# A change to a kernel

A Trainium2 kernel in raw Bass. Each change is traced through the code before it is run; then its result is given, and at the end why.

## The inputs

From the reference program:

~~~python
kernel_name = 'mk_gnn_resnorm_d2_gnn_r8_30dd6c'
~~~

The reference program's inputs, by name, type and shape:

~~~text
x: float32 [6250, 128]
src: int32 [106250]
dst: int32 [106250]
edge_attr_3: float32 [106250, 3]
edge_type_4: int32 [106250]
edge_weight: float32 [106250]
L0_gnn_W_up0: float32 [32, 32]
L0_gnn_W_up1: float32 [32, 32]
L0_gnn_mlp_w0: float32 [8, 64]
L0_gnn_mlp_b0: float32 [64]
L0_gnn_mlp_w1: float32 [64, 64]
L0_gnn_mlp_b1: float32 [64]
L0_gnn_mlp_w2: float32 [64, 128]
L0_gnn_mlp_b2: float32 [128]
L0_gnn_W_out0: float32 [64, 32]
L0_gnn_W_out1: float32 [64, 32]
L1_gnn_W1: float32 [4, 256, 128]
L1_gnn_b1: float32 [4, 128]
L1_gnn_W2: float32 [4, 128, 128]
L1_gnn_b2: float32 [4, 128]
L1_gnn_attn_w: float32 [4, 256]
L1_gnn_attn_b: float32 [4]
L1_gnn_w_ih: float32 [384, 128]
L1_gnn_w_hh: float32 [384, 128]
L1_gnn_b_ih: float32 [384]
L1_gnn_b_hh: float32 [384]
L1_gnn_ln_gamma: float32 [128]
L1_gnn_ln_beta: float32 [128]
~~~

## The kernel

This version passes the check below. Parts that the changes do not touch are left out, as marked.

~~~python
import concourse.bass as bass
from concourse import mybir
from concourse.alu_op_type import AluOpType as ALU
from contextlib import ExitStack
P = 128
N = 6250
E = 106250
H = 128
MUL = 32
NB = 8
T = 4
WIN = 32
TPS = 8
PPS = TPS // 2
SLOTS = 4
STEPS = -(-E // (P * TPS))
TILES = STEPS * TPS
LTILES = TILES + 2 * TPS
NT = -(-N // P)
# ... lines 20 to 22 left out
GRP = 7
NG = NT // GRP
PW = H + 1
HID = 64
ECH = 16
SPC = STEPS // (ECH // 2)
HALF = P * TPS // 2
LN_EPS = 1e-5
OUT_OF_RANGE = 1024.0
UN = 2 * P
# ... lines 33 to 50 left out
class Own:
    def __init__(self, eng, sem):
        self.eng, self.sem, self.n = eng, sem, 0
    def did(self, ins):
        self.n += 1
        ins.then_inc(self.sem, 1)
        return self.n
    def then(self, ins):
        self.eng.wait_ge(self.sem, self.did(ins))
class Mem:
    def __init__(self, nc, ctx):
        self.nc, self.ctx = nc, ctx
    def sb(self, name, shape, dt=f32):
        return self.ctx.enter_context(self.nc.sbuf_tensor(name, shape, dt))
    def ps(self, name, shape, dt=f32):
        return self.ctx.enter_context(self.nc.psum_tensor(name, shape, dt))
    def sem(self, name):
        return self.ctx.enter_context(self.nc.semaphore(name))
    def sems(self, name, n):
        return [self.sem(f"{name}{k}") for k in range(n)]
def build(nc, a, out):
    top = ExitStack()
    with top:
        m = Mem(nc, top)
        k = dict(
# ... lines 76 to 80 left out
            typef=m.sb("typef", [P, LTILES]),
            start=m.sb("start", [1, LTILES // 2], i32),
            n_left=m.sb("n_left", [1, 2], i32),
            zero=m.sb("zero", [P, 512]),
            part=m.sb("part", [P, 1]),
# ... lines 86 to 92 stand in the diff
            key_row=nc.dram_tensor("key_row_d", [STEPS + 2, TPS * P], bf16).ap(),
            x1=nc.dram_tensor("x1_d", [NP, H], f32).ap(),
            x1_t=nc.dram_tensor("x1_t_d", [P, CHUNKS * CH * P], f32).ap(),
            p_tab=nc.dram_tensor("p_tab_d", [NP * T, PW], f32).ap(),
            q_tab=nc.dram_tensor("q_tab_d", [CHUNKS * CH * P * T, PW], f32).ap(),
        )
        later = update_weights(nc, m)
        with ExitStack() as until_edges1:
# ... lines 101 to 109 stand in the diff
        leftover1(nc, a, k, dram, later, out)
def layer0_weights(nc, m):
    return dict(
        w0=m.sb("w0", [2 * NB, P]), b0=m.sb("b0", [P, 1]),
        w1=m.sb("w1", [P, P]), b1=m.sb("b1", [P, 1]),
        w2=m.sb("w2", [P, 2 * P]),
        b2=m.sb("b2", [3, 4 * P], bf16), ones=m.sb("ones", [3, P], bf16),
        y=m.sb("y", [P, TILES, 3]),
        dloc=m.sb("dloc0", [P, LTILES]),
# ... lines 119 to 124 stand in the diff
        att_b=m.sb("att_b", [3, T]), w_p=m.sb("w_p", [P, T, PW]),
    )
def update_weights(nc, m):
    return dict(
        w2=m.sb("w2_1", [P, T, H]), b2=m.sb("b2_1", [P, H]), w_ih=m.sb("w_ih", [P, 3 * H]),
# ... lines 130 to 153 left out
def load_later(e, a, w, v, sem):
# ... lines 155 to 168 left out
    pairs += [(w["b2"][WIN * p:WIN * p + T, :], a["b2"]) for p in range(PPS)]
    for to, source in pairs:
        e.dma_start(to, source).then_inc(sem, 16)
    return len(pairs)
def split3(e, own, src, hi, mid, lo, rest):
    own.then(e.tensor_copy(hi, src))
    own.then(e.tensor_tensor(rest, src, hi, ALU.subtract))
# ... lines 176 to 182 stand in the diff
        cols = SPC * HALF
        at = 2 * NACC0
        emb = acc[:, at:at + cols]
        vec = acc[:, at + cols:at + cols + 3 * TILES].rearrange("p (t c) -> p t c", c=3)
        vec2 = acc[:, at + cols + 3 * TILES:at + cols + 6 * TILES].rearrange("p (t c) -> p t c", c=3)
        spans = [slice(lo * HALF, hi * HALF) for lo, hi in ((0, SPC // 2), (SPC // 2, SPC))]
        src_i, dst_i, type_i = (m.sb(n, [P, LTILES], i32) for n in ("src_i", "dst_i", "type_i"))
        start_i = m.sb("start_i", [P, LTILES // 2], i32)
        dstf, hit = (m.sb(n, [P, LTILES]) for n in ("dstf", "hit"))
# ... lines 192 to 195 left out
        p_idx, q_idx = src_i[:].bitcast(u32), dst_i[:].bitcast(u32)
# ... lines 197 to 204 left out
        key_r = acc[0:rows, 2 * row + PPS:keys].bitcast(bf16)
        ld_row, row_ok, row_st = m.sem("ld_row"), m.sem("row_ok"), m.sem("row_st")
        centre_i, centre = m.sb("centre_i", [P, 1], i32), m.sb("centre", [P, 1])
# ... lines 208 to 210 left out
        XT, BANKS = GRP * P, 3
        def in_order(group, chunk):
            for g in range(SLOTS):
                group(g)
            for s in range(SPC):
                chunk(s)
                if s % 2 and SLOTS + s // 2 < NG:
# ... lines 218 to 225 stand in the diff
            "ld_len", "ld_dst", "ld_type", "ld_src", "ld_start", "ld_wide", "ld_vec", "ld_w", "ld_up", "ld_b2"))
        ld_x = m.sems("ld_x", SLOTS)
        up_clear, w_clear, gate = (m.sem(n) for n in ("up_clear", "w_clear", "gate"))
        v_own, s_own, g_own = (m.sem(n) for n in ("v_own", "s_own", "g_own"))
        len_ok, len_st, exp_ok, norm_ok, root_ok, hits_ok, count_ok, idx_ok = (m.sem(n) for n in (
            "len_ok", "len_st", "exp_ok", "norm_ok", "root_ok", "hits_ok", "count_ok", "idx_ok"))
        emb_st, stored, mm_ok, tab_ok = (m.sem(n) for n in ("emb_st", "stored", "mm_ok", "tab_ok"))
        tab_st = m.sems("tab_st", 2)
        wide_mm, row_clear, centre_ok = (m.sem(n) for n in ("wide_mm", "row_clear", "centre_ok"))
        with nc.Block() as block:
            @block.sync
            def _(e):
# ... lines 238 to 240 left out
                for u in range(SLOTS):
                    e.dma_start(w["idx"][:, u, :], a["src"].bitcast(u32)[:, u * TPS:(u + 1) * TPS])\
                        .then_inc(w["idx_in"][u], 16)
# ... lines 244 to 247 left out
                e.dma_start(emb[0:ECH, :], dram["length"]).then_inc(ld_wide, 16)
                e.wait_ge(w_clear, 3)
                for half in range(2):
                    lo, hi = HID * half, HID * (half + 1)
                    e.dma_start(w["w0"][NB * half:NB * (half + 1), lo:hi], a["mlp_w0"]).then_inc(ld_w, 16)
                    e.dma_start(w["w1"][lo:hi, lo:hi], a["mlp_w1"]).then_inc(ld_w, 16)
                    e.dma_start(w["w2"][lo:hi, P * half:P * (half + 1)], a["mlp_w2"]).then_inc(ld_w, 16)
                    e.dma_start(w["b0"][lo:hi, :], a["mlp_b0"]).then_inc(ld_w, 16)
                    e.dma_start(w["b1"][lo:hi, :], a["mlp_b1"]).then_inc(ld_w, 16)
# ... lines 257 to 264 left out
                for n, span in enumerate(spans):
                    e.wait_ge(exp_ok, n + 1)
                    first, steps = span.start // HALF, (span.stop - span.start) // HALF
                    for g in range(ECH // 2):
                        at_step = SPC * g + first
# ... lines 270 to 281 stand in the diff
            def _(e):
# ... lines 283 to 292 left out
                def node_rows(g):
                    e.wait_ge(mm_ok, g + 1)
                    if g + SLOTS < NG:
# ... lines 296 to 298 left out
                    e.activation(tab[:, g % 2], ps_m[:, g % 2, 0:GRP, :], ACT.Copy, scale=float(MUL) ** -0.5)\
                        .then_inc(tab_ok, 1)
                def square(s):
# ... lines 302 to 308 stand in the diff
                e.activation(norm2[:], norm2[:], ACT.Sqrt).then_inc(root_ok, 1)
# ... lines 310 to 315 stand in the diff
                e.memset(w_up[:], 0.0).then_inc(up_clear, 1)
                own.then(e.iota(centre_i[:], pattern=[[0, 1]], base=0, channel_multiplier=1))
                own.then(e.memset(of_row[:], 1.0))
                own.then(e.affine_select(out=of_row[:], in_=of_row[:], compare_op=ALU.is_ge, fill=0.0, base=0,
                                         pattern=[[1, P]], channel_multiplier=-NB))
                e.affine_select(out=of_row[:], in_=of_row[:], compare_op=ALU.is_ge, fill=0.0, base=NB - 1,
                                pattern=[[-1, P]], channel_multiplier=NB).then_inc(row_clear, 1)
# ... lines 323 to 331 left out
                e.memset(w["w0"][:], 0.0).then_inc(w_clear, 1)
                e.memset(w["w1"][:], 0.0).then_inc(w_clear, 1)
# ... lines 334 to 339 left out
                node0_g = dram["node0"].rearrange("(p t) f -> p t f", p=P)
                for g in range(NG):
                    e.wait_ge(tab_ok, g + 1)
                    e.sem_inc(gate, 1)
                    e.dma_start(node0_g[:, g * GRP:(g + 1) * GRP, :], tab[:, g % 2])\
                        .then_inc(tab_st[g % 2], 16)
# ... lines 346 to 352 stand in the diff
            @block.vector
            def _(e):
# ... lines 355 to 357 left out
                own.then(e.tensor_scalar(beyond, length, 1.0, OUT_OF_RANGE, ALU.is_gt, ALU.mult))
                e.scalar_tensor_tensor(length, length, 0.0, beyond, ALU.max, ALU.add).then_inc(len_ok, 1)
                e.wait_ge(g_own, 8)
                own.then(e.tensor_scalar(centre_i[:], centre_i[:], NB - 1, None, ALU.bitwise_and))
                e.tensor_scalar(centre[:], centre_i[:], -1.0, None, ALU.mult).then_inc(centre_ok, 1)
                own.then(e.tensor_scalar(over_i[:], over_i[:], P - SLOTS, None, ALU.bitwise_and))
                own.then(e.tensor_scalar(over_r[:], over_i[:], float(UN // SLOTS), -2.0 * UN, ALU.mult, ALU.add))
# ... lines 365 to 371 stand in the diff
                own.then(e.tensor_copy(startf[:], start_i[:]))
                pairs = "p (g t) -> p g t"
                of_step = startf[:].rearrange("p (j q) -> p j q", q=PPS)[:, :, 0]
                own.then(e.scalar_tensor_tensor(startf[:], past, float(LAST), startf[:], ALU.min, ALU.max))
                own.then(e.tensor_tensor(startf[:], startf[:], hit[:, 0:LTILES // 2], ALU.min))
                own.did(e.tensor_copy(k["start"][:], startf[0:1, :]))
                own.did(e.tensor_tensor(w["dloc"][:].rearrange(pairs, t=TPS), dstf[:].rearrange(pairs, t=TPS),
# ... lines 379 to 385 left out
                own.did(e.tensor_scalar(w["w0"][:], w["w0"][:], float(NB) ** 0.5, None, ALU.mult))
# ... lines 387 to 389 left out
                for r in range(3):
                    own.then(e.tensor_scalar(b2_of[:, r:r + 1], k["part"][0:3, :], float(r), None, ALU.is_equal))
                own.then(e.tensor_scalar(w["b2"][:], b2_parts[0][:], b2_of[:, 0:1], None, ALU.mult))
# ... lines 393 to 398 stand in the diff
                own.then(e.tensor_scalar(norm2[:], norm2[:], 3.0 ** 0.5, None, ALU.mult))
                own.did(e.tensor_tensor(w["y"][:], vec, spread(norm2[:], 2, 3), ALU.mult))
                e.wait_ge(ld_type, 16)
# ... lines 402 to 408 stand in the diff
                                         ALU.max, ALU.min))
# ... lines 410 to 412 left out
                e.scalar_tensor_tensor(key_r, dst_r, float(T), type_r.bitcast(i32), ALU.mult, ALU.add)\
                    .then_inc(row_ok, 1)
                own.did(e.scalar_tensor_tensor(k["key"][:], k["typef"][:], float(WIN), k["dloc"][:],
                                               ALU.mult, ALU.add))
# ... lines 417 to 420 left out
                e.sem_inc(hits_ok, 1)
                own.then(e.scalar_tensor_tensor(k["key"][:], k["key"][:], 1.0, hit[:], ALU.add, ALU.mult))
                own.did(e.tensor_scalar(k["key"][:], k["key"][:], 1.0, None, ALU.subtract))
                e.wait_ge(row_st, 16)
# ... lines 425 to 428 left out
            def _(e):
                def node_rows(g):
                    e.wait_ge(ld_x[g % SLOTS], 16 * (g // SLOTS + 1))
                    if g >= 2:
                        e.wait_ge(tab_ok, g - 1)
                    for t in range(GRP):
                        last = e.matmul(ps_m[:, g % 2, t, :], x_t[g % SLOTS][:, t * P:(t + 1) * P], w_up[:],
                                        start=True, stop=True)
                    last.then_inc(mm_ok, 1)
                def widen(s):
                    if s == 0:
                        e.wait_ge(row_clear, 1)
# ... lines 441 to 450 stand in the diff
    return [e.alloc_register(f"{tag}_start{p}") for p in range(PPS)]
# ... lines 452 to 454 left out
def gather_step(e, idx, table, buf, landed, h):
    for t in range(TPS):
        e.indirect_dma_start(
            out=buf[:, h, t, :], out_offset=None, in_=table,
            in_offset=bass.IndirectOffsetOnAxis(ap=idx[:, h, t:t + 1], axis=0),
        ).then_inc(landed[h], 16)
def gather_loop(e, idx, idx_in, table, buf, landed, used, gate, first=0):
    slots = len(landed)
    with e.Fori(first, STEPS // slots) as i:
        for h in range(slots):
            e.wait_ge(idx_in[h], i * 16 + 16)
            e.sem_inc(gate, 1)
            e.wait_ge(used, i * slots + (h + 1))
            e.sem_inc(gate, 1)
# ... lines 469 to 471 left out
def layer0_mlp3(e, w, h2, ps_w):
    for bank in range(2):
        e.matmul(ps_w[:, 4 * bank:4 * bank + 4, :], w["ones"][:], w["b2"][:], start=True, stop=False)
    for t in range(PPS):
        last = e.matmul(ps_w[:, 2 * t:2 * t + 2, :], h2[:, t * P:(t + 1) * P], w["w2"][:], start=False,
                        stop=t % 2 == 1)
    return last
class Messages:
# ... lines 480 to 494 left out
    def w3_product(self, e, wt):
        return e.tensor_tensor(self.cols[1][:, :, 3, :], wt[:, :, 3, :], self.vy[:, :, 0, :], ALU.mult)
    def by_component(self, e, tile, y):
        for c in range(3):
            last = e.activation(self.cols[1][:, tile, c, :], self.ws[:, tile, :], ACT.Copy, scale=y[:, c:c + 1])
# ... lines 500 to 522 stand in the diff
            m.sem(n + "_0") for n in ("o_mm", "x_ld", "x_used", "own_x", "gate_x", "var_ok", "root_ok", "x1_ok",
                                      "t_mm", "t_ok", "p_mm", "p_even", "p_odd"))
        x1_st, xt_st, p_st, pad_st = (m.sem(n + "_0") for n in ("x1_st", "xt_st", "p_st", "pad_st"))
# ... lines 526 to 532 left out
        ends = [ps_h[:], ps_w[:, 0, 4:8, :].rearrange("p t f -> p (t f)"), ps_x[:],
                ps_w[:, 1, 4:8, :].rearrange("p t f -> p (t f)"), ps_w[:, 0, 0:4, :].rearrange("p t f -> p (t f)"),
                ps_w[:, 1, 0:4, :].rearrange("p t f -> p (t f)")]
        with nc.Block() as block:
            @block.sync
            def _(e):
# ... lines 539 to 546 stand in the diff
                    e.sem_inc(gate_x, 1)
                    e.dma_start(v["x_in"], x_g[:, bass.ds(g * UB, UB), :]).then_inc(x_ld, 16)
                def store_tables(g):
                    e.wait_ge(p_even, g * 2 + 2)
                    e.sem_inc(gate_x, 1)
                    e.wait_ge(p_odd, g * 2 + 3)
                    e.sem_inc(gate_x, 1)
                    e.dma_start(p_g[:, bass.ds(g * UB, UB), :], v["p_buf"]).then_inc(p_st, 16)
                def store_x1(g):
                    e.wait_ge(x1_ok, g + 1)
                    e.sem_inc(gate_x, 1)
                    e.dma_start(x1_g[:, bass.ds(g * UB, UB), :], v["x1"]).then_inc(x1_st, 16)
                def store_x1_t(g):
                    e.wait_ge(t_ok, g + 1)
                    e.sem_inc(gate_x, 1)
# ... lines 562 to 569 stand in the diff
                        if before and u == 1:
                            store_tables(i - (LAG + 1))
                        if unit and u == 2:
                            if not last:
                                load_x(i - (LAG - 1))
                            store_x1(i - LAG)
# ... lines 576 to 582 stand in the diff
                for s in (x1_st, xt_st, p_st):
                    e.sem_inc(s, 16)
# ... lines 585 to 597 left out
                for t in range(END):
                    e.wait_ge(p_even, 2 * UNITS + 1 + t)
                    e.wait_ge(p_odd, 2 * UNITS + 2 + t)
# ... lines 601 to 618 stand in the diff
                                                    .rearrange("p t c -> p (t c)"))
                    return last
                CLEAR = (T * NACC - v["end"]) // (LAG * SLOTS)
                assert CLEAR * LAG * SLOTS == T * NACC - v["end"]
                def clear_high(j):
                    e.activation(k["acc"][:, bass.ds(j * CLEAR + v["end"], CLEAR)],
                                 k["zero"][:, 0:1].to_broadcast([P, CLEAR]), ACT.Copy)
                def copy_sums(g, added):
                    e.wait_ge(acc_own, added + 2)
                    e.wait_ge(o_mm, g + 1)
                    e.sem_inc(gate_x, 1)
                    e.activation(v["sums"], acc[:, :, bass.ds(g * UN, UN)], ACT.Copy).then_inc(sums_ok, 1)
                def clear_sums(g):
                    e.wait_ge(sums_ok, g + 1)
                    e.sem_inc(gate_x, 1)
                    e.activation(acc[:, :, bass.ds(g * UN, UN)], k["zero"][:].rearrange("p (b n) -> p b n", b=2),
                                 ACT.Copy)
                def root(value, n):
                    e.preload_act_table(ACT.Sqrt)
                    e.wait_ge(var_ok, value)
                    e.activation(rstd[:, 0:n], rstd[:, 0:n], ACT.Sqrt).then_inc(root_ok, 1)
                def nodes_t(g):
                    e.wait_ge(t_mm, g + 1)
                    e.wait_ge(xt_st, g * 16 + 16)
                    e.activation(v["x1_t"], ps_x[:, 0:UN], ACT.Copy).then_inc(t_ok, 1)
                def table_out(g, t):
# ... lines 645 to 647 left out
                    e.activation(v["p_buf"][:, t, HW:2 * HW], ps_x[:, 0:HW], ACT.Copy).then_inc(p_odd, 1)
                def steps(i, unit, before, last=False):
                    for u in range(SLOTS):
                        j, h = i * SLOTS + u, u % 2
# ... lines 652 to 658 stand in the diff
                        if unit and u == 2:
                            nodes_t(i - LAG)
# ... lines 661 to 667 stand in the diff
                            copy_sums(i - LAG, i * SLOTS)
                        if unit and u == 1:
                            clear_sums(i - LAG)
# ... lines 671 to 679 stand in the diff
                with e.Fori(LAG + 1, LOOPS - 1) as i:
                    steps(i, True, True)
# ... lines 682 to 685 left out
                e.activation(v["x1_te"], ps_w[:, 1, 0:END, :].rearrange("p t f -> p (t f)"), ACT.Copy).then_inc(t_ok, 1)
# ... lines 687 to 689 left out
            @block.tensor
            def _(e):
# ... lines 692 to 703 stand in the diff
                                        stop=t == TPS - 1)
                    return last
# ... lines 706 to 709 left out
                def half_table(to, nodes, b):
                    some = slice(b * HW, (b + 1) * HW)
                    e.matmul(to[:, 0:HW], w["ones"][:], v["bias"][:, some], start=True, stop=False)
                    e.matmul(to[:, 0:HW], nodes, v["w_p"][:, some], start=False, stop=True).then_inc(p_mm, 1)
# ... lines 714 to 724 left out
                def table(g, t, b):
# ... lines 726 to 731 left out
                    half_table(ps_x, v["x1_t"][:, t * P:(t + 1) * P], b)
                def steps(i, unit, before, last=False):
                    for u in range(SLOTS):
                        j, h = i * SLOTS + u, u % 2
                        e.wait_ge(half_ok, j + 1)
                        e.wait_ge(acc_own, j + 1)
# ... lines 738 to 744 stand in the diff
                            nodes_t(i - LAG)
# ... lines 746 to 752 stand in the diff
                        if unit and u == 0:
# ... lines 754 to 756 left out
                        if unit and u == 3:
# ... lines 758 to 771 stand in the diff
                e.sem_inc(o_mm, 1)
# ... lines 773 to 780 left out
                e.wait_ge(acc_own, STEPS + 2)
# ... lines 782 to 794 left out
            def _(e):
# ... lines 796 to 799 left out
                def add(j, h):
                    e.load([reg], k["start"][0:1, bass.ds(j * PPS, 1)])
                    at = acc[:, :, bass.ds(e.snap(reg, min_val=0, max_val=N), P)]
                    e.wait_ge(sum_mm, j + 1)
                    e.wait_ge(acc_own, j + 2)
                    e.tensor_tensor(at, at, ps_a[:, h, 0:2, :], ALU.add).then_inc(acc_own, 1)
                def residual(x1, out, x_in, x_value, done, n):
# ... lines 807 to 815 left out
                    e.sem_inc(gate_x, 1)
# ... lines 817 to 830 left out
                def table_out(g, t):
# ... lines 832 to 834 left out
                    e.tensor_copy(v["p_buf"][:, t, 0:HW], ps_x[:, 0:HW]).then_inc(p_even, 1)
                def weights():
# ... lines 837 to 854 left out
                    own_w.then(e.tensor_scalar(v["bias"], v["parts"][:, 0, :], row_of[:, 0:1], None, ALU.mult))
                    for r in range(1, 3):
                        last = e.scalar_tensor_tensor(v["bias"], v["parts"][:, r, :], row_of[:, r:r + 1], v["bias"],
                                                      ALU.mult, ALU.add)
                        own_w.then(last)
                    e.sem_inc(w_ok, 1)
                def messages(i, u, first=False, unit=False, before=False, last=False):
# ... lines 862 to 864 left out
                    e.wait_ge(landed[u], i * (16 * TPS) + 16 * TPS)
                    mine.vy_product(e, vec, y).then_inc(own, 1)
                    e.wait_ge(w_mm, j + 1)
                    mine.ws_product(e, wt, s).then_inc(ws_ok, 1)
                    mine.w0_product(e, wt, s)
                    mine.w2_product(e, wt, vec).then_inc(half_ok, 1)
                    e.wait_ge(own, j * 3 + 1)
                    mine.dot_sum(e, 1).then_inc(own, 1)
                    e.wait_ge(half_ok, j + 1)
                    e.sem_inc(used, 1)
# ... lines 875 to 879 left out
                    mine.w3_product(e, wt).then_inc(plain_ok, 1)
# ... lines 881 to 890 left out
                e.sem_inc(used, SLOTS)
# ... lines 892 to 914 left out
class Turns:
    def __init__(self, turn, gate):
        self.turn, self.gate = turn, gate
    def length(self, plan):
        return sum(x[0] * self.length(x[1]) if isinstance(x[0], int) else 1 for x in plan)
    def emit(self, e, name, plan, done=0, index=()):
        for x in plan:
# ... lines 922 to 927 left out
            else:
                who, work = x
                if who == name:
                    e.wait_ge(self.turn, done + 1)
                    e.sem_inc(self.gate, 1)
                    work(e, index).then_inc(self.turn, 1)
                done = done + 1
def run_if_left(nc, k, m, layer, plan):
    turns = Turns(m.sem("turn"), m.sem("turn_gate"))
    with nc.Block() as block:
        def part(name):
            def run(e):
                flag = e.alloc_register(f"left{layer}_{name}")
                e.load([flag], k["n_left"][0:1, layer:layer + 1])
                with e.If_ne(flag, 0):
                    if name == "sync":
                        e.sem_inc(turns.turn, 1)
# ... lines 945 to 949 left out
def arrived(e, sem, value, turn_nop):
    e.wait_ge(sem, value)
    e.sem_inc(turn_nop, 1)
    return e.nop()
def gather_all(e, idx, table, buf, sem):
    for t in range(TPS):
        e.indirect_dma_start(out=buf[:, t, :], out_offset=None, in_=table,
                             in_offset=bass.IndirectOffsetOnAxis(ap=idx[:, t:t + 1], axis=0)).then_inc(sem, 16)
def leftover0(nc, a, k, dram, w, v):
    with ExitStack() as ctx:
        m = Mem(nc, ctx)
        idx, emb = m.sb("idx_l", [P, TPS], u32), m.sb("emb_l", [2 * NB, HALF])
        gx, msgs = m.sb("gx_l", [P, TPS, H]), Messages(m, "_l")
        h1, h2 = m.sb("h1_l", [P, HALF]), m.sb("h2_l", [P, HALF])
        hot, at_node = m.sb("hot_l", [P, TPS, P]), m.sb("at_node", [P, TPS])
        ps_h, ps_w, ps_a = m.ps("ps_hl", [P, HALF]), m.ps("ps_wl", [P, TPS, H]), m.ps("ps_al", [P, 2, P])
# ... lines 966 to 968 left out
        ps_p, out_l = m.ps("ps_pl", [P, 2, 512]), m.sem("out_l")
        p_g = dram["p_tab"].rearrange("(t p y) f -> p t (y f)", p=P, y=T)
        in_l, gather_l, nop = m.sem("in_l"), m.sem("gather_l"), m.sem("nop_l")
# ... lines 972 to 974 left out
        def load(e, index):
            j, = index
            e.dma_start(emb[:], dram["emb"][bass.ds(j, 1)].rearrange("s r n -> (s r) n")).then_inc(in_l, 16)
            e.dma_start(idx[:], src_v[:, bass.ds(j * TPS, TPS)]).then_inc(in_l, 16)
# ... lines 979 to 1006 left out
        def silu(e, to, bias):
            e.preload_act_table(ACT.Silu)
            return e.activation(to[:], ps_h[:], ACT.Silu, bias=bias[:])
# ... lines 1010 to 1025 left out
        def store(e, index):
            nodes = bass.ds(index[0] * P, P)
            e.dma_start(dram["x1"][nodes, :], x_row[:]).then_inc(out_l, 16)
            e.dma_start(dram["x1_t"][:, nodes], x1_t[:]).then_inc(out_l, 16)
# ... lines 1030 to 1062 left out
def leftover1(nc, a, k, dram, w, out):
    with ExitStack() as ctx:
        m = Mem(nc, ctx)
        idx, idx_q = m.sb("idx_r", [P, TPS], u32), m.sb("idx_rq", [P, TPS], u32)
# ... lines 1067 to 1073 left out
        in_r, gather_r, out_r, nop = m.sem("in_r"), m.sem("gather_r"), m.sem("out_r"), m.sem("nop_r")
# ... lines 1075 to 1078 left out
        def load(e, index):
            j, = index
            cols = bass.ds(j * TPS, TPS)
            e.dma_start(idx[:], dram["p_idx"][:, cols]).then_inc(in_r, 16)
            e.dma_start(idx_q[:], dram["q_idx"][:, cols]).then_inc(in_r, 16)
# ... lines 1084 to 1118 left out
        def load_nodes(e, index):
            nodes = bass.ds(index[0] * P, P)
            e.dma_start(x_t[:], dram["x1_t"][:, nodes]).then_inc(in_r, 16)
            e.dma_start(x_row[:], dram["x1"][nodes, :]).then_inc(in_r, 16)
            return arrived(e, in_r, index[0] * 32 + (STEPS * 48 + 32), nop)
        def node_sums(e, index):
            nodes = bass.ds(index[0] * P, P)
# ... lines 1126 to 1185 left out
        last = e.tensor_scalar(out[:, t, :], x[:, t, :], mv[:, t, 0:1], rstd[:, t:t + 1],
                               ALU.subtract, ALU.mult)
    return last
def edges1(nc, k, dram, later, nodes, out):
    with ExitStack() as ctx:
# ... lines 1191 to 1193 left out
        idx = m.sb("idx1", [P, SLOTS, TPS], u32)
        gp = m.sb("gp", [P, SLOTS, TPS, PW])
        win = m.sb("win", [P, 2, PPS, PW])
        key_row = m.sb("key_row", [P, 2, TPS * P], bf16)
# ... lines 1198 to 1208 left out
        idx_in, landed = m.sems("idx_in1", SLOTS), m.sems("landed1", SLOTS)
        win_in, row_in = m.sems("win_in", 2), m.sems("row_in", 2)
        (used, gate, hot_ok, hx_ok, e_mm, pre_ok, score_ok, hid_ok, sc_ok, sum_mm, acc_own, score_own, zero_ok) = (
            m.sem(n + "_1") for n in ("used", "gate", "hot_ok", "hx_ok", "e_mm", "pre_ok", "score_ok", "hid_ok",
                                      "sc_ok", "sum_mm", "acc_own", "score_own", "zero_ok"))
        w2, b2, w_ih, w_hh, b_ih, b_hh, gamma, beta = (later[n] for n in (
# ... lines 1215 to 1223 left out
        q_mm, q_ev = m.sem("q_mm"), m.sem("q_ev")
# ... lines 1225 to 1227 left out
        (b_ok, a_mm, a_ok, rz_mm, rz_ok, hi_mm, cand_ok, tanh_ok, new_ok, n_mm, mid_ok, xt_ld, xt_used, xr_ld, xr_used,
         y_ok, y_st, own_f, own_n, var_ok, root_ok, rec_ok, res_ok, gate_v) = (
            m.sem(n + "_v") for n in ("b_ok", "a_mm", "a_ok", "rz_mm", "rz_ok", "hi_mm", "cand_ok", "tanh_ok", "new_ok",
# ... lines 1231 to 1237 left out
        iota_ok = m.sem("iota_ok1")
        minus_half, half_ok = m.sb("minus_half1", [P, 2]), m.sem("half_ok1")
        with nc.Block() as block:
# ... lines 1241 to 1246 left out
            def load_idx(e, j, u):
                e.dma_start(idx[:, u, :], dram["p_idx"][:, bass.ds(j * TPS, TPS)]).then_inc(idx_in[u], 16)
            @block.sync
            def _(e):
# ... lines 1251 to 1264 left out
                for s in q_st:
                    e.sem_inc(s, 16)
# ... lines 1267 to 1290 left out
                def store(g, n):
                    e.wait_ge(y_ok, g + 1)
                    e.dma_start(out_g[:, bass.ds(g * (UN // P), n // P), :], mid[:, 0:n // P, :]).then_inc(y_st, 16)
                for s in (xt_used, xr_used):
                    e.sem_inc(s, 1)
                e.sem_inc(y_st, 16)
# ... lines 1297 to 1310 left out
                for h in range(2):
                    e.wait_ge(win_in[h], 16 * PPS * (STEPS // 2 + 1))
                    e.wait_ge(row_in[h], 16 * (STEPS // 2 + 1))
            @block.gpsimd
            def _(e):
                e.memset(minus_half[:], -0.5).then_inc(half_ok, 1)
                e.wait_ge(half_ok, 1)
# ... lines 1318 to 1323 left out
            def _(e):
# ... lines 1325 to 1342 left out
                def candidate(g, n):
                    e.wait_ge(cand_ok, g + 2)
                    e.activation(cand[:, 0:n], cand[:, 0:n], ACT.Tanh, bias=b_ih[:, 2:3]).then_inc(tanh_ok, 1)
# ... lines 1346 to 1356 left out
                def steps(i, unit, before, last=False, table=False):
                    for u in range(SLOTS):
# ... lines 1359 to 1375 left out
                        if not last:
                            e.wait_ge(landed[u], i * (16 * TPS) + 16 * TPS)
# ... lines 1378 to 1407 left out
            def _(e):
# ... lines 1409 to 1415 left out
                def node_sums(g, n, steps_done):
                    nodes = bass.ds(g * UN, n)
                    e.wait_ge(acc_own, steps_done * PPS + 1)
# ... lines 1419 to 1422 left out
                    e.matmul(ps_u[:, 0, 0:n], b2[:], k["acc_s"][:, nodes], start=False, stop=True).then_inc(a_mm, 1)
# ... lines 1424 to 1448 left out
                def steps(i, unit, before, table=False):
                    for u in range(SLOTS):
# ... lines 1451 to 1478 left out
                        last.then_inc(sum_mm, 1)
# ... lines 1480 to 1518 left out
                                    spread(k["typef"][:, tiles], 2, T), ALU.is_equal)
# ... lines 1520 to 1717 left out
~~~

## The check

Each version is built for the chip and then run in the instruction-level simulator with its race detector on. The run must end, and the outputs must be finite and agree with the reference within bounds. A version can fail by a data race, a semaphore race, a deadlock, NaN or inf, wrong values, a read of memory that it has not written, or a refusal by the build. The simulator fills memory that was never written with NaN and refuses most reads of bytes that still belong to an earlier tile. The race detector takes semaphore waits and drains, with what follows from them, as order. Queue order serves between TensorE's matmuls and transposes, except in the row-tile case below; on another engine it does not order a compute instruction's write after an earlier compute instruction's read, whatever the distance. It also counts as data races, when nothing orders them, two engines on one PSUM bank and 32-partition quadrant, reads included; two matmuls from different row tiles of one tiling mode into one bank and quadrant; and two Pool instructions in which different Q7 cores both read or both write the same 16 partitions, the cores being counted from each operand's start partition. A wait on an engine's compute instruction covers its earlier compute instructions. Most reads of SBUF or PSUM bytes last written under another tensor's name are refused, padding included.

## Change 1, to the kernel above

~~~diff
--- before.py
+++ after.py
@@ -86,7 +86,7 @@
         )
         dram = dict(
             length=nc.dram_tensor("length_d", [ECH, SPC * HALF], f32).ap(),
-            emb=nc.dram_tensor("emb_d", [STEPS, 2 * NB, HALF], f32).ap(),
+            emb=nc.dram_tensor("emb_d", [STEPS + 1, 2 * NB, HALF], f32).ap(),
             node0=nc.dram_tensor("node0_d", [NP, H], f32).ap(),
             p_idx=nc.dram_tensor("p_idx_d", [P, LTILES], u32).ap(),
             q_idx=nc.dram_tensor("q_idx_d", [P, LTILES], u32).ap(),
@@ -101,9 +101,11 @@
             later.update(between_weights(nc, Mem(nc, until_edges1)))
             with ExitStack() as layer0:
                 w = layer0_weights(nc, Mem(nc, layer0))
-                prepare(nc, a, k, dram, dict(w, b2_1=later["b2"]))
                 nodes = node_views(k, later)
-                edges0(nc, a, k, dram, w, later, nodes)
+                with ExitStack() as until_leftover0:
+                    mlp = first_mlp(Mem(nc, until_leftover0))
+                    prepare(nc, a, k, dram, dict(w, b2_1=later["b2"]), mlp)
+                    edges0(nc, a, k, dram, w, later, nodes, mlp)
                 leftover0(nc, a, k, dram, w, nodes)
         k["acc_s"] = m.sb("acc_s", [P, NACC])
         edges1(nc, k, dram, later, nodes, out)
@@ -119,6 +121,22 @@
         idx=m.sb("idx0", [P, SLOTS, TPS], u32), gx=m.sb("gx0", [P, SLOTS, TPS, H]),
         idx_in=m.sems("idx_in", SLOTS), landed=m.sems("landed", SLOTS),
     )
+def first_mlp(m):
+    return dict(
+        h1=m.sb("h1", [P, HALF]), h2=m.sb("h2", [P, HALF]),
+        ps_h=m.ps("ps_h", [P, HALF]), ps_x=m.ps("ps_x", [P, 512]), ps_w=m.ps("ps_w", [P, 2, TPS, H]),
+        h1_mm=m.sem("h1_mm"), h1_ok=m.sem("h1_ok"), h2_mm=m.sem("h2_mm"), h2_ok=m.sem("h2_ok"), w_mm=m.sem("w_mm"),
+    )
+def layer0_silu(e, w, mlp, layer, value):
+    mm, ok = (mlp["h1_mm"], mlp["h1_ok"]) if layer == 1 else (mlp["h2_mm"], mlp["h2_ok"])
+    e.wait_ge(mm, value)
+    e.activation(mlp[f"h{layer}"][:], mlp["ps_h"][:], ACT.Silu, bias=w[f"b{layer - 1}"][:]).then_inc(ok, 1)
+def layer0_second(e, w, mlp, value):
+    e.wait_ge(mlp["h1_ok"], value)
+    e.matmul(mlp["ps_h"][:], w["w1"][:], mlp["h1"][:], start=True, stop=True).then_inc(mlp["h2_mm"], 1)
+def layer0_third(e, w, mlp, h, value):
+    e.wait_ge(mlp["h2_ok"], value)
+    layer0_mlp3(e, w, mlp["h2"], mlp["ps_w"][:, h]).then_inc(mlp["w_mm"], 1)
 def between_weights(nc, m):
     return dict(
         out_a=m.sb("out_a", [P, MUL]), out_b=m.sb("out_b", [P, MUL]), att=m.sb("att", [P, 2, T]),
@@ -176,7 +194,7 @@
     own.then(e.tensor_copy(mid, rest))
     own.then(e.tensor_tensor(rest, rest, mid, ALU.subtract))
     own.then(e.tensor_copy(lo, rest))
-def prepare(nc, a, k, dram, w):
+def prepare(nc, a, k, dram, w, mlp):
     with ExitStack() as ctx:
         m = Mem(nc, ctx)
         acc = k["acc"]
@@ -218,8 +236,9 @@
                     group(SLOTS + s // 2)
         x_t = [w["gx"][:, u].rearrange("p t f -> p (t f)")[:, 0:XT] for u in range(SLOTS)]
         tab = m.sb("tab", [P, 2, GRP, H])
-        ps_m = m.ps("ps_m", [P, 2, 8, P])
-        ps_b = m.ps("ps_b", [P, BANKS, HALF])
+        ps_m = mlp["ps_w"]
+        ps_b = [mlp["ps_h"], mlp["ps_x"], m.ps("ps_b", [P, HALF])]
+        mlp_ok = m.sem("mlp_ok")
         ps_n = m.ps("ps_n", [1, 2])
         of_row = m.sb("of_row", [ECH, P])
         ld_len, ld_dst, ld_type, ld_src, ld_start, ld_wide, ld_vec, ld_w, ld_up, ld_b2 = (m.sem(n) for n in (
@@ -270,12 +289,8 @@
                         e.dma_start(dram["emb"][at_step:at_step + steps].rearrange("s r n -> r s n"),
                                     emb[2 * NB * g:2 * NB * (g + 1), span].rearrange("r (s n) -> r s n", s=steps))\
                             .then_inc(emb_st, 16)
-                e.wait_ge(row_ok, 1)
-                e.dma_start(dram["key_row"], key_r).then_inc(row_st, 16)
-                e.wait_ge(idx_ok, 1)
-                e.dma_start(dram["p_idx"], p_idx).then_inc(stored, 16)
-                e.dma_start(dram["q_idx"], q_idx).then_inc(stored, 16)
-                e.wait_ge(stored, 16 * 2)
+                e.dma_start(dram["emb"][STEPS], k["zero"][0:2 * NB, :]).then_inc(stored, 16)
+                e.wait_ge(stored, 16 * 3)
                 e.wait_ge(emb_st, 16 * ECH)
                 e.wait_ge(ld_w, 16 * 10)
             @block.scalar
@@ -302,7 +317,7 @@
                     if s == 0:
                         e.wait_ge(centre_ok, 1)
                     e.wait_ge(wide_mm, s + 1)
-                    e.activation(emb[:, s * HALF:(s + 1) * HALF], ps_b[:, s % BANKS, :], ACT.Square, bias=centre[:],
+                    e.activation(emb[:, s * HALF:(s + 1) * HALF], ps_b[s % BANKS][:], ACT.Square, bias=centre[:],
                                  scale=float(NB - 1)).then_inc(s_own, 1)
                 in_order(node_rows, square)
                 e.wait_ge(norm_ok, 1)
@@ -310,6 +325,16 @@
                 e.wait_ge(s_own, SPC)
                 for n, span in enumerate(spans):
                     e.activation(emb[:, span], emb[:, span], ACT.Exp, scale=-0.5).then_inc(exp_ok, 1)
+                e.preload_act_table(ACT.Silu)
+                layer0_silu(e, w, mlp, 1, 1)
+                layer0_silu(e, w, mlp, 2, 1)
+                e.wait_ge(idx_ok, 1)
+                e.dma_start(dram["p_idx"], p_idx).then_inc(stored, 16)
+                e.dma_start(dram["q_idx"], q_idx).then_inc(stored, 16)
+                layer0_silu(e, w, mlp, 1, 2)
+                layer0_silu(e, w, mlp, 2, 2)
+                e.wait_ge(row_ok, 1)
+                e.dma_start(dram["key_row"], key_r).then_inc(row_st, 16)
             @block.gpsimd
             def _(e):
                 own = Own(e, g_own)
@@ -346,7 +371,7 @@
                 for h in range(2):
                     e.wait_ge(tab_st[h], 16 * ((NG + 1 - h) // 2))
                     e.sem_inc(gate, 1)
-                for u in range(SLOTS):
+                for u in range(SLOTS - 1):
                     e.wait_ge(w["idx_in"][u], 16)
                     e.sem_inc(gate, 1)
                     gather_step(e, w["idx"], dram["node0"], w["gx"], w["landed"], u)
@@ -365,7 +390,7 @@
                 own.then(e.tensor_scalar(over_r[:], over_r[:], float(LAST), None, ALU.min))
                 own.did(e.tensor_scalar(full_r[:], k["part"][:], float(CH * P), float(CH * P - WIN), ALU.mult, ALU.add))
                 own.did(e.memset(one[:], 1.0))
-                e.memset(w["ones"][:], 1.0)
+                own.did(e.memset(w["ones"][:], 1.0))
                 e.wait_ge(ld_dst, 16)
                 e.wait_ge(ld_start, 16)
                 own.did(e.tensor_copy(dstf[:], dst_i[:]))
@@ -393,6 +418,7 @@
                 for r in range(1, 3):
                     own.then(e.scalar_tensor_tensor(w["b2"][:], b2_parts[r][:], b2_of[:, r:r + 1], w["b2"][:],
                                                     ALU.mult, ALU.add))
+                e.sem_inc(mlp_ok, 1)
                 e.wait_ge(root_ok, 1)
                 own.then(e.tensor_scalar(norm2[:], norm2[:], 1e-12, None, ALU.add))
                 own.then(e.reciprocal(norm2[:], norm2[:]))
@@ -402,7 +428,7 @@
                 own.then(e.tensor_copy(k["typef"][:], type_i[:]))
                 e.wait_ge(ld_src, 16)
                 own.did(e.scalar_tensor_tensor(p_idx, src_i[:], float(T), k["typef"][:], ALU.mult, ALU.add))
-                own.did(e.scalar_tensor_tensor(q_idx, dstf[:], float(T), k["typef"][:], ALU.mult, ALU.add))
+                own.then(e.scalar_tensor_tensor(q_idx, dstf[:], float(T), k["typef"][:], ALU.mult, ALU.add))
                 e.sem_inc(idx_ok, 1)
                 e.wait_ge(ld_row, 16 * 3)
                 own.then(e.tensor_scalar(start_r.bitcast(i32), start_r.bitcast(i32), over_r[0:rows, :], full_r[0:rows, :],
@@ -441,10 +467,24 @@
                         e.wait_ge(ld_wide, 16)
                     if s >= BANKS:
                         e.wait_ge(s_own, s - BANKS + 1)
-                    e.matmul(ps_b[:, s % BANKS, :], of_row[:], emb[0:ECH, s * HALF:(s + 1) * HALF], start=True,
+                    e.matmul(ps_b[s % BANKS][:], of_row[:], emb[0:ECH, s * HALF:(s + 1) * HALF], start=True,
                              stop=True).then_inc(wide_mm, 1)
                 e.wait_ge(ld_up, 16 * 4)
                 in_order(node_rows, widen)
+                def first(j):
+                    e.matmul(mlp["ps_h"][:], w["w0"][:], emb[0:2 * NB, j * HALF:(j + 1) * HALF], start=True, stop=True)\
+                        .then_inc(mlp["h1_mm"], 1)
+                e.wait_ge(mlp_ok, 1)
+                e.wait_ge(s_own, SPC)
+                e.wait_ge(tab_ok, NG)
+                e.wait_ge(exp_ok, 1)
+                first(0)
+                layer0_second(e, w, mlp, 1)
+                layer0_third(e, w, mlp, 0, 1)
+                first(1)
+                layer0_second(e, w, mlp, 2)
+                e.wait_ge(mlp["h2_ok"], 2)
+                first(2)
                 e.wait_ge(hits_ok, 1)
                 e.matmul(ps_n[:], one[:], n_hit[:], start=True, stop=True).then_inc(count_ok, 1)
 def start_registers(e, tag):
@@ -500,23 +540,21 @@
         return last
     def tile(self, t, b):
         return self.msg[:, b, t * H:(t + 1) * H]
-def edges0(nc, a, k, dram, w, later, v):
+def edges0(nc, a, k, dram, w, later, v, mlp):
     with ExitStack() as ctx:
         m = Mem(nc, ctx)
         idx, gx, idx_in, landed = (w[n] for n in ("idx", "gx", "idx_in", "landed"))
         emb = m.sb("emb0", [2 * NB, 2, HALF])
-        h1, h2 = m.sb("h1", [P, HALF]), m.sb("h2", [P, HALF])
         msgs = [Messages(m, str(h)) for h in range(2)]
         hot = m.sb("hot0", [P, 2, TPS, P])
         stats, mv, rstd = m.sb("stats0", [P, END, 6]), m.sb("mv0", [P, END, 2]), m.sb("rstd0", [P, END])
         row_of = m.sb("row_of", [3, 3])
-        ps_h, ps_x = m.ps("ps_h", [P, HALF]), m.ps("ps_x", [P, 512])
-        ps_w = m.ps("ps_w", [P, 2, TPS, H])
+        ps_h, ps_x, ps_w = (mlp[n] for n in ("ps_h", "ps_x", "ps_w"))
         ps_a = m.ps("ps_a", [P, 2, 4, P])
         emb_in = m.sems("emb_in", 2)
-        used, gate, h1_mm, h1_ok, h2_mm, h2_ok, w_mm, half_ok, plain_ok, ws_ok, y_ok, own, sum_mm, acc_own = (
-            m.sem(n) for n in ("used", "gate0", "h1_mm", "h1_ok", "h2_mm", "h2_ok", "w_mm", "half_ok", "plain_ok",
-                               "ws_ok", "y_ok", "own0", "sum_mm", "acc_own"))
+        h1_mm, h2_ok, w_mm = (mlp[n] for n in ("h1_mm", "h2_ok", "w_mm"))
+        used, gate, half_ok, plain_ok, ws_ok, y_ok, own, sum_mm, acc_own = (
+            m.sem(n) for n in ("used", "gate0", "half_ok", "plain_ok", "ws_ok", "y_ok", "own0", "sum_mm", "acc_own"))
         later_ld, iota_ok, w_ok, w_own, sums_ok = (m.sem(n) for n in ("later_ld", "iota_ok", "w_ok", "w_own0",
                                                                                 "sums_ok0"))
         o_mm, x_ld, x_used, own_x, gate_x, var_ok, root_ok, x1_ok, t_mm, t_ok, p_mm, p_even, p_odd = (
@@ -539,8 +577,8 @@
                 def load_idx(j, u):
                     e.dma_start(idx[:, u, :], src_v[:, bass.ds(j * TPS, TPS)]).then_inc(idx_in[u], 16)
                 def load_emb(j, h):
-                    e.wait_ge(h1_mm, j + 1)
-                    e.dma_start(emb[:, h, :], dram["emb"][bass.ds(j + 2, 1)].rearrange("s r n -> (s r) n"))\
+                    e.wait_ge(h1_mm, j + 4)
+                    e.dma_start(emb[:, h, :], dram["emb"][bass.ds(j + 5, 1)].rearrange("s r n -> (s r) n"))\
                         .then_inc(emb_in[h], 16)
                 def load_x(g):
                     e.wait_ge(x_used, g + 1)
@@ -562,8 +600,8 @@
                     e.dma_start(dram["x1_t"][:, bass.ds(g * UN, UN)], v["x1_t"]).then_inc(xt_st, 16)
                 def steps(i, unit, before, last=False):
                     for u in range(SLOTS):
-                        if not last or u < SLOTS - 2:
-                            load_emb(i * SLOTS + u, u % 2)
+                        if not last:
+                            load_emb(i * SLOTS + u, 1 - u % 2)
                         if not last:
                             e.wait_ge(landed[u], i * (16 * TPS) + 16 * TPS)
                             load_idx(i * SLOTS + (u + SLOTS), u)
@@ -576,7 +614,7 @@
                         if unit and u == 3:
                             store_x1_t(i - LAG)
                 for h in range(2):
-                    e.dma_start(emb[:, h, :], dram["emb"][h]).then_inc(emb_in[h], 16)
+                    e.dma_start(emb[:, 1 - h, :], dram["emb"][h + 3]).then_inc(emb_in[1 - h], 16)
                 assert load_later(e, a, later, v, later_ld) == N_LATER
                 e.dma_start(dram["x1_t"][:, NP:], k["zero"][:, 0:CHUNKS * CH * P - NP]).then_inc(pad_st, 16)
                 e.sem_inc(x_used, 1)
@@ -601,18 +639,18 @@
                     e.dma_start(p_g[:, NT - END + t, :], v["p_buf_e"][:, t, :]).then_inc(pad_st, 16)
                 e.wait_ge(later_ld, 16 * N_LATER)
                 for h in range(2):
-                    e.wait_ge(emb_in[h], 16 * (STEPS // 2))
+                    e.wait_ge(emb_in[h], 16 * (STEPS // 2 - 1))
                 for s in (x1_st, xt_st, p_st):
                     e.wait_ge(s, 16 * (UNITS + 1))
                 e.wait_ge(pad_st, 16 * (4 + END))
             @block.gpsimd
             def _(e):
+                e.wait_ge(idx_in[SLOTS - 1], 16)
+                e.sem_inc(gate, 1)
+                gather_step(e, idx, dram["node0"], gx, landed, SLOTS - 1)
                 gather_loop(e, idx, idx_in, dram["node0"], gx, landed, used, gate, first=1)
             @block.scalar
             def _(e):
-                def silu(out, bias, mm, ok, value):
-                    e.wait_ge(mm, value)
-                    e.activation(out[:], ps_h[:], ACT.Silu, bias=bias[:]).then_inc(ok, 1)
                 def components(j, h, tiles):
                     for t in tiles:
                         last = msgs[h].by_component(e, t, w["y"][:, bass.ds(j * TPS + t, 1), :]
@@ -652,7 +690,7 @@
                         e.wait_ge(ws_ok, j + 1)
                         components(j, h, range(0, TPS // 2))
                         if not last or u < SLOTS - 2:
-                            silu(h1, w["b0"], h1_mm, h1_ok, j + 3)
+                            layer0_silu(e, w, mlp, 1, j + 3)
                         components(j, h, range(TPS // 2, TPS)).then_inc(y_ok, 1)
                         if before and u == 0:
                             table_out(i - (LAG + 1), 1)
@@ -661,7 +699,7 @@
                         if unit and u == 3:
                             table_out(i - LAG, 0)
                         if not last or u < SLOTS - 2:
-                            silu(h2, w["b1"], h2_mm, h2_ok, j + 3)
+                            layer0_silu(e, w, mlp, 2, j + 3)
                         if not unit:
                             clear_high(j)
                         if unit and u == 0:
@@ -671,9 +709,6 @@
                             root(i - (LAG - 1), UB)
                             e.preload_act_table(ACT.Silu)
                 e.preload_act_table(ACT.Silu)
-                for n in range(2):
-                    silu(h1, w["b0"], h1_mm, h1_ok, n + 1)
-                    silu(h2, w["b1"], h2_mm, h2_ok, n + 1)
                 with e.Fori(0, LAG) as i:
                     steps(i, False, False)
                 steps(LAG, True, False)
@@ -692,12 +727,6 @@
                 def first(h, emb_value):
                     e.wait_ge(emb_in[h], emb_value)
                     e.matmul(ps_h[:], w["w0"][:], emb[:, h, :], start=True, stop=True).then_inc(h1_mm, 1)
-                def second(value):
-                    e.wait_ge(h1_ok, value)
-                    e.matmul(ps_h[:], w["w1"][:], h1[:], start=True, stop=True).then_inc(h2_mm, 1)
-                def third(h, value):
-                    e.wait_ge(h2_ok, value)
-                    layer0_mlp3(e, w, h2, ps_w[:, h]).then_inc(w_mm, 1)
                 def sums(h, b):
                     for t in range(TPS):
                         last = e.matmul(ps_a[:, h, b, :], msgs[h].tile(t, b), hot[:, h, t, :], start=t == 0,
@@ -738,7 +767,7 @@
                         sums(h, 0)
                         e.wait_ge(plain_ok, j + 1)
                         if not last or u < SLOTS - 1:
-                            third(1 - h, j + 2)
+                            layer0_third(e, w, mlp, 1 - h, j + 2)
                         if before and u == 0:
                             table(i - (LAG + 1), 1, 1)
                         if unit and u == 2:
@@ -746,7 +775,7 @@
                         if unit and u == 3:
                             table(i - LAG, 0, 1)
                         if not last or u < SLOTS - 2:
-                            second(j + 3)
+                            layer0_second(e, w, mlp, j + 3)
                         e.wait_ge(plain_ok, j + 2)
                         e.wait_ge(y_ok, j + 1)
                         sums(h, 1).then_inc(sum_mm, 1)
@@ -758,14 +787,7 @@
                             table(i - LAG, 1, 0)
                         if not last or u < SLOTS - 3:
                             e.wait_ge(h2_ok, j + 3)
-                            first(1 - h, i * (16 * SLOTS // 2) + 16 * ((u + 3) // 2 + 1))
-                first(0, 16)
-                second(1)
-                third(0, 1)
-                first(1, 16)
-                second(2)
-                e.wait_ge(h2_ok, 2)
-                first(0, 32)
+                            first(1 - h, i * (16 * SLOTS // 2) + 16 * (u // 2 + 1))
                 e.sem_inc(acc_own, 2)
                 e.sem_inc(plain_ok, 1)
                 e.sem_inc(p_odd, 1)
~~~

### Trace

1. Hunks in order.
- `dram["emb"]` grows to STEPS+1 rows.
- `build` adds the scope `until_leftover0`, makes `mlp`, and calls `node_views` earlier.
- `first_mlp` holds h1, h2, ps_h, ps_x, ps_w and five semaphores. Three helpers issue silu, second and third.
- `prepare` takes `mlp`. `ps_m` becomes `ps_w`, and `ps_b` becomes a list of ps_h, ps_x and one own bank.
- Sync loses the stores of key_row, p_idx and q_idx, and gains a store of zeros to `emb[STEPS]`. `stored` is now awaited at 48.
- Scalar gains four silu calls and the three stores.
- Gpsimd gathers only slots 0 to 2 in `prepare`.
- Vector counts the `ones` memset, waits on the q_idx write, and increments `mlp_ok`.
- Tensor gains first, second and third for the opening steps.
- `edges0` loses its opening MLP, loads emb at j+5, flips slot parity, changes the final emb_in count, and gathers slot 3 itself.

2. Constants. STEPS = ceil(106250/1024) = 104, TILES = 832, SPC = 104//8 = 13, NT = 49, NG = 7, and there are 26 loops of four slots. HALF = 512.

3. PSUM space. In `prepare`: ps_h 1 bank, ps_x 1, ps_w 2·8·128·4 = 8 KiB = 4 banks, ps_b 1, ps_n 1, which totals 8. In `edges0`: 6 plus ps_a with 2, again 8. `leftover0` runs after `until_leftover0` closes, so the six banks are free there. SBUF growth in `prepare` is 4 KiB for h1 and h2, while `edges0` keeps the same pair; the total cannot be formed from the printed lines.

4. Does the first MLP read valid embeddings? `first(j)` reads `emb[0:2 * NB, j * HALF:(j + 1) * HALF]` for j = 0, 1, 2. The stores to DRAM take group g = 0 from rows 0..15, with at_step = first, so row block 0 and column block j are exactly step j. Span 0 covers steps 0..5, and `e.wait_ge(exp_ok, 1)` is met by the Exp on it. The bytes belong to `acc`, under that same name. The start partition is 0 for both w0 and emb.

5. Are the weights ready? `mlp_ok` follows `own.then` on w["b2"], and that wait is on the shared `v_own` count. It therefore covers the w0 scaling (`own.did`) and the `ones` memset, which the diff turned into `own.did`. Lines 387 to 389 are left out. Scalar inherits the order through h1_mm.

6. PSUM conflicts in `prepare`. ps_h is also ps_b[0], read by Square; `wait_ge(s_own, SPC)` closes that. ps_w[:, 0] is ps_m[:, 0], read by the table copies; `wait_ge(tab_ok, NG)` closes that. Then first(0), h1_mm=1; silu gives h1_ok=1; second(1) overwrites ps_h after that; silu gives h2_ok=1; third(0) waits on it, so first(1) may overwrite ps_h. Silu of h1 for value 2 waits h1_mm ≥ 2, which covers second(1)'s read of h1. Silu of h2 for value 2 waits h2_mm ≥ 2, which comes after third(0)'s read of h2. first(2) waits h2_ok ≥ 2. The end state is h1_mm 3, h1_ok 2, h2_mm 2, h2_ok 2, w_mm 1, the same as the removed opening left.

7. Can `prepare` hang? Vector waits `row_st`, which scalar now issues after h2_ok reaches 2. That needs tensor, which needs mlp_ok (given before vector waits root_ok), s_own, tab_ok and exp_ok, all earlier on scalar. Scalar's idx_ok needs vector past root_ok, which scalar gave before Exp. Tensor's `hits_ok` is incremented before vector waits `row_st`. No cycle appears.

8. Is the index store ordered? p_idx is `own.did`, q_idx is now `own.then`, and only then comes `sem_inc(idx_ok, 1)`. Since a sequencer increment is no completion signal (the Trainium skill, PSUM page), the added wait matters, and it is present. `stored` gets 16 from sync and 32 from scalar; only the total of 48 is awaited.

9. The store `dram["emb"][STEPS]` from `k["zero"][0:2 * NB, :]`: both are [16, 512]. Who writes zero, and before what? Its memset is in left-out lines. Sync has passed exp_ok ≥ 2 by then, so a memset early on vector, or before a gpsimd compute instruction it waited for, directly or through other engines' waits, is ordered; one that no such wait covers would race. The printed lines do not decide it.

10. Does vector's clearing after `row_st` meet the new reads by first(2)? `row_st` can fire before first(2) completes. Lines 425 to 428 are left out. The embeddings start at `at = 2 * NACC0`, above the two planes that layer 0 accumulates in, and clear_high in `edges0` handles the upper end. Sync's stores of emb were already in flight beside that clearing, so a wider clear is unlikely.

11. The emb ring. Opening: h=0 puts step 3 in slot 1, h=1 puts step 4 in slot 0. `load_emb(j, 1 - u % 2)` loads step j+5: j=0 gives step 5 in slot 1, j=1 gives step 6 in slot 0. Its wait h1_mm ≥ j+4 is first(j+3), the last reader of that slot. Tensor at j=0 takes step 3 from slot 1 at 16; j=1 takes step 4 from slot 0 at 16; j=2 takes step 5 at 32; j=3 takes step 6 at 32. Middle trip i=10, u=2: j=42, step 45, slot 1, its 22nd load; the value is 10·32 + 16·2 = 352 = 22·16. Last: i=25, u=0, step 103, value 816 = 51·16, and odd steps 3..103 are 51 loads. The last load has j=99, row 104 = STEPS, which exists and was filled. Slot 0 holds even steps 4..104, 51 loads too, and the final wait is 16·(52−1).

12. Does sync's later wait block anything? At j it now stands until tensor's end of step j. Afterwards it issues idx for j+4, load_x for the next unit, and stores for units already computed. Tensor's step j needs gathers through j only. nodes_t at u=2 needs the x1_t store issued at u=3 of the earlier trip; table_out at u=3 needs the store from u=1. Those precede, so no cycle is visible.

13. Slot 3's gather. `wait_ge(idx_in[SLOTS - 1], 16)` comes first in `edges0`'s gpsimd block. The second idx load waits landed[3] ≥ 128, so no other increment can meet that wait. node0 stores were awaited through tab_st in `prepare`. The first=1 loop then waits at 32.

14. Removed names: h1, h2, h1_ok and h2_mm have no remaining printed use in `edges0`, since silu, second and third come from the helpers. The four silu values in the loop still start at j+3, matching step 6's end state.

15. Weighing. Counts, parity, banks and order all agree. The riskiest new access is first(0..2) on shared ps_h and `acc`, closed by `e.wait_ge(s_own, SPC)` and `e.wait_ge(exp_ok, 1)`. Residual doubt lies in the unseen memset of zero and the unseen weight lines, where a data race would be met. The forecast is a pass.

Verdict before the run: it passes the check (chance of passing: 77 in 100).

### Result

The version passed the check. It also gave the right result on a Trainium2 chip.

## Why change 1 passed

A near version failed with a data race:

~~~text
RaceCondition: Single-core race (core 0)
READ(src_i) without proper synchronization with prior op WRITE(src_i) which is DVE instruction #38, but this READ is only synchronized with DVE instructions through #37. The current op is SDMA packets on HWDGE queue of Activation (qActDynamicHW) engines 0,1,2,3,4,5,6,7,8,9,10,11,12,13,14,15 (#11 on engine 0).
[cut]
~~~

From that version to this one:

~~~diff
--- before.py
+++ after.py
@@ -391,5 +391,5 @@
                 own.did(e.tensor_scalar(full_r[:], k["part"][:], float(CH * P), float(CH * P - WIN), ALU.mult, ALU.add))
                 own.did(e.memset(one[:], 1.0))
-                e.memset(w["ones"][:], 1.0)
+                own.did(e.memset(w["ones"][:], 1.0))
                 e.wait_ge(ld_dst, 16)
                 e.wait_ge(ld_start, 16)
@@ -429,5 +429,5 @@
                 e.wait_ge(ld_src, 16)
                 own.did(e.scalar_tensor_tensor(p_idx, src_i[:], float(T), k["typef"][:], ALU.mult, ALU.add))
-                own.did(e.scalar_tensor_tensor(q_idx, dstf[:], float(T), k["typef"][:], ALU.mult, ALU.add))
+                own.then(e.scalar_tensor_tensor(q_idx, dstf[:], float(T), k["typef"][:], ALU.mult, ALU.add))
                 e.sem_inc(idx_ok, 1)
                 e.wait_ge(ld_row, 16 * 3)
~~~

The easiest place to break is the index store, now issued from scalar. In the passing kernel, sync waited `row_ok` before `idx_ok`. `row_ok` is incremented on completion by the later vector write of `key_r`, which also covers the writes of `p_idx` and `q_idx`. After the change, scalar waits `idx_ok` and stores at once, and `row_ok` comes only later.

`e.sem_inc(idx_ok, 1)` is a sequencer increment. The Trainium skill's PSUM page says such an increment does not signal completion of earlier engine work. In the near version, both index writes used `own.did`, so nothing held that increment until they finished. The message names a read of `src_i` on the Activation queue, synchronized only through DVE #37, against its write, #38. `p_idx` is `src_i` bitcast, so #38 is likely the `p_idx` write.

`own.then` on the `q_idx` write waits for that instruction, and a wait covers the engine's earlier ones, so both writes are finished before the increment.

Counting the `ones` memset does not bear on this message. Later `own.then` waits before `mlp_ok` cover the memset either way.

The trace in hindsight. The forecast was right. Step 8 decided it: it set "q_idx is now `own.then`" against the sequencer increment. It did not name the `row_ok` wait that had protected the old order. Step 14 miscounts: the loop holds two silu calls per step, not four, and both take j+3; its conclusion stands. The pass settles, for the checker, the left-out zero memset of step 9, the clearing of step 10, the weight lines of step 5, and the SBUF total left open in step 3. Steps 5, 9 and 10 rested partly on left-out lines. The emb ring recounts as stated: 51 loads per slot, the last from row 104 at j=99, and a final wait of 816.

To carry over. When a store moves to another engine and drops an earlier completion wait, check that a bare `sem_inc` releasing it follows a wait on the last write it must cover.
